# A change to a kernel

A Trainium2 kernel in raw Bass. Each change is traced through the code before it is run; then its result is given, and at the end why.

## The inputs

From the reference program:

~~~python
kernel_name = 'mk_cond_resid_d4_seqx_r8_3bb197'
~~~

The reference program's inputs, by name, type and shape:

~~~text
x: float32 [32, 32, 512]
itok_B_3_7: int32 [32]
itok_B_0_15: int32 [32]
itok_B_0_2: int32 [32]
itok_Bx16_0_63: int32 [32, 16]
itok_B_207_1644: int32 [32]
L0_cond_A: float32 [8, 512, 16]
L0_cond_B: float32 [8, 16, 512]
L1_cond_weight: float32 [16, 512, 512]
L2_cond_W: float32 [512, 512]
L2_cond_lora_A: float32 [5, 512, 32]
L2_cond_lora_B_w: float32 [512, 32]
L3_cond_Wq: float32 [4096, 512]
L3_cond_Wk: float32 [1024, 512]
L3_cond_Wv: float32 [1024, 512]
L3_cond_Wo: float32 [512, 4096]
L3_cond_q_norm_w: float32 [128]
L3_cond_k_norm_w: float32 [128]
L3_cond_k_cache: float32 [64, 32, 8, 128]
L3_cond_v_cache: float32 [64, 32, 8, 128]
~~~

## The kernel

This version passes the check below. Parts that the changes do not touch are left out, as marked.

~~~python
from contextlib import ExitStack
import concourse.bass as bass
from concourse import mybir
F32 = mybir.dt.float32
F32R = mybir.dt.float32r
BF16 = mybir.dt.bfloat16
F16 = mybir.dt.float16
I32 = mybir.dt.int32
I16 = mybir.dt.int16
ALU = mybir.AluOpType
ACT = mybir.ActivationFunctionType
ds = bass.ds
P = 128
B, S, DM = 32, 32, 512
T = B * S
KC = DM // P
TC = T // 512
TT = T // P
BPT = P // S
BPC = 512 // S
HD = 128
HQ, HK = 32, 8
REP = HQ // HK
HALVES = 2
KVH = HK // HALVES
QH = HQ // HALVES
PAGES, PSIZE, NPP = 64, 32, 16
L = NPP * PSIZE
KEYS = L + S
KPAD = 640
KCH = KPAD // P
VCH = L // P
SLOTS = KVH + QH
BLK = 6
OBLK = 4
NBLK = BLK + OBLK
# ... lines 37 to 44 stand in the diff
EPS = 1e-6
SCALE = HD ** -0.5
NEG = -1e30
# ... lines 48 to 55 left out
C_N = C_FREQ + HD // 2
def build(nc, a, out):
    with ExitStack() as ctx:
# ... lines 59 to 62 left out
        x_t = sb("x_t", [P, KC, T])
        x_hi = sb("x_hi", [P, KC, T], F32R)
        x_lo = sb("x_lo", [P, KC, T], F32R)
        rope_c = sb("rope_c", [P, 2, TT, HD])
        rope_s = sb("rope_s", [P, 2, TT, HD])
# ... lines 68 to 70 left out
        len_b = sb("len_b", [P, B + 1])
        v_rows = sb("v_rows", [P, HALVES, B, VCH], I16)
        k_rows = sb("k_rows", [P, HALVES, B, PPP], I16)
        v_idx = sb("v_idx", [P, 2, VCH], I32)
        k_idx = sb("k_idx", [P, 2, PPP], I32)
        ids_row = sb("ids_row", [1, B], I32)
        pages_row = sb("pages_row", [1, B, NPP], I32)
        stat = sb("stat", [P, 2, 6, 4])
        SQ, VAR, INV, Y0, NT, RSTD = range(6)
# ... lines 80 to 82 left out
        at = [-(-nc.sbuf_base // 32) * 32]
        def place(name, shape, dt=F32, p=P):
            t = nc.alloc_sbuf_tensor_at(name, [p] + shape, dt, offset=at[0])
            size = mybir.dt.size(dt)
            for n in shape:
                size *= n
            at[0] += -(-size // 32) * 32
            return t
        store_at = at[0]
        qk = place("qk", [B, SLOTS, S])
        region = at[0]
        at[0] = store_at
        ids0 = place("ids0", [B], I32)
        ids2 = place("ids2", [B], I32)
        mask0 = place("mask0", [B])
        mask2 = place("mask2", [B])
        mask24 = place("mask24", [B])
        lens = place("lens", [B], I32)
        len_tok = place("len_tok", [TT], I32)
        pos = place("pos", [TT])
        bt_v = place("bt_v", [B, VCH], I32)
        bt_k = place("bt_k", [B, PPP], I32)
        norm_w = place("norm_w", [2, HD])
        iota_f = place("iota_f", [L])
        ang = place("ang", [TT, HD // 2])
        cyc = place("cyc", [TT, HD // 2])
        turns = place("turns", [TT, HD // 2])
        sin_t = place("sin_t", [TT, HD // 2])
        sin_h = place("sin_h", [TT, HD // 2])
        cos_t = place("cos_t", [TT, HD // 2])
        at[0] = region
        w_exp = place("w_exp", [4, KC, DM])
# ... lines 115 to 117 left out
        w2a = place("w2a", [KC, N2 * R2])
        w2b = place("w2b", [DM])
        low = place("low", [T])
# ... lines 121 to 128 stand in the diff
        r_out = place("r_out", [2, 512])
        b_sq = place("b_sq", [512])
        at[0] = work
# ... lines 132 to 145 stand in the diff
        w0_in, w2_in = sem("w0_in"), sem("w2_in")
        exp_in = [sem(f"exp_in{s}") for s in range(4)]
        w_in_done = sem("w_in_done")
        q_in = [sem(f"q_in{p}") for p in range(2)]
# ... lines 150 to 161 left out
        l1_done, l1_added = sem("l1_done"), sem("l1_added")
        l2_low_done, l2_low_masked, l2_done, l2_added = (
            sem("l2_low_done"), sem("l2_low_masked"), sem("l2_done"), sem("l2_added"))
        x_hi_ready, x_lo_ready = sem("x_hi_ready"), sem("x_lo_ready")
        w_hi_done, w_lo_done = sem("w_hi_done"), sem("w_lo_done")
        proj_done, sq_done, var_done, inv_done, y0_done = (
            sem("proj_done"), sem("sq_done"), sem("var_done"), sem("inv_done"), sem("y0_done"))
        newton, rstd_done, roped, summed, rn_done = (
            sem("newton"), sem("rstd_done"), sem("roped"), sem("summed"), sem("rn_done"))
        qk_turned, qk_stored, v_copied = sem("qk_turned"), sem("qk_stored"), sem("v_copied")
        v_padded, idx_copied, mask_done = sem("v_padded"), sem("idx_copied"), sem("mask_done")
        s_done, max_done, exp_done, p_turned = (
            sem("s_done"), sem("max_done"), sem("exp_done"), sem("p_turned"))
        pt_a, pt_b, pv_done, inv_l, o_norm, o_turned, o_stored = (
            sem("pt_a"), sem("pt_b"), sem("pv_done"), sem("inv_l"), sem("o_norm"),
# ... lines 177 to 186 stand in the diff
            for p in range(2):
                eng.wait_ge(v_stored[p], 64 * g + 64)
        def settle(eng):
            eng.sem_inc(settled, 1)
        @block.sync
        def _(sp):
            sp.dma_start(ids_row[:], a["ids1"].unsqueeze(0)).then_inc(ids_in, 16)
            sp.dma_start(x_t[:, :, chunk(0)], a["x_t"][:, :, chunk(0)]).then_inc(x_in[0], 16)
            sp.dma_start(w0b[:], a["l0_b"]).then_inc(w0_in, 16)
            sp.dma_start(w0a[:], a["l0_a"]).then_inc(w0_in, 16)
            sp.dma_start(x_t[:, :, chunk(1)], a["x_t"][:, :, chunk(1)]).then_inc(x_in[1], 16)
            sp.wait_ge(ids_in, 16)
            def load_expert(b, s):
                e = sp.value_load(ids_row[0:1, ds(b, 1)], min_val=0, max_val=15)
                if not isinstance(b, int):
                    sp.wait_ge(l1_done, b - 3)
                sp.dma_start(w_exp[:, s], a["l1_w"][ds(e, 1)].rearrange("e p k n -> p (e k) n")
                             ).then_inc(exp_in[s], 16)
            for s in range(4):
                load_expert(s, s)
            sp.dma_start(w2[:], a["l2_w"]).then_inc(w2_in, 16)
            sp.dma_start(w2a[:], a["l2_a"]).then_inc(w2_in, 16)
            for r in range(P // R2):
                sp.dma_start(w2b[R2 * r:R2 * (r + 1)], a["l2_b"]).then_inc(w2_in, 16)
            with sp.Fori(1, B // 4) as i:
                for s in range(4):
# ... lines 213 to 255 stand in the diff
                    load_block(NBLK * g + j)
            for c in range(TC):
                for oc in range(KC):
                    sp.wait_ge(d_added, ADD_AHEAD + 8 * (HALVES - 1) + KC * c + oc + 1)
                    sp.dma_start(out[:, oc, chunk(c)], x_t[:, oc, chunk(c)]).then_inc(out_stored, 16)
# ... lines 261 to 270 stand in the diff
            def qk_tile(g, j, t, first, par):
                m = 8 * j + t
                pool.wait_ge(roped, QKT * g + m + 1)
                c4 = r_cos[:, t % 2].rearrange("p (h d) -> p h d", h=4)
                s4 = r_sin[:, t % 2].rearrange("p (h d) -> p h d", h=4)
                half = HD // 2
# ... lines 277 to 297 stand in the diff
                n = B * g + b
                row = k_rows[:, :].rearrange("p g b c -> p (g b) c")
                nc.gpsimd.tensor_copy(k_idx[:, p], row[:, ds(n, 1)]).then_inc(idx_copied, 1)
                pool.wait_ge(idx_copied, 2 * n + 1)
# ... lines 302 to 308 stand in the diff
                row = v_rows[:, :].rearrange("p g b c -> p (g b) c")
                nc.gpsimd.tensor_copy(v_idx[:, p], row[:, ds(n, 1)]).then_inc(idx_copied, 1)
                pool.wait_ge(idx_copied, 2 * n + 2)
# ... lines 312 to 341 stand in the diff
            act.dma_start(ids0[:], a["ids0"].partition_broadcast(P)).then_inc(const_in, 16)
            act.dma_start(ids2[:], a["ids2"].partition_broadcast(P)).then_inc(const_in, 16)
            act.dma_start(lens[:], a["lens"].partition_broadcast(P)).then_inc(setup_in, 16)
            for q in range(4):
                rows = slice(32 * q, 32 * (q + 1))
                act.dma_start(len_tok[rows], a["lens_q"][q].partition_broadcast(S)).then_inc(setup_in, 16)
# ... lines 348 to 355 left out
            nc.scalar.activation(sin_h[:], ang[:], ACT.Sin, scale=0.5).then_inc(sin_ready, 1)
            for c in range(TC):
                for kc in range(KC):
# ... lines 359 to 365 stand in the diff
            def store_qk(g, m, j, t):
                act.wait_ge(qk_turned, QKT * g + m + 1)
                nc.scalar.copy(
                    qk[:, BPT * t:BPT * (t + 1), ds(4 * j, 4), :],
                    ps[:, 4 + t % 2].rearrange("p (h b s) -> p b h s", h=4, b=BPT)
                ).then_inc(qk_stored, 1)
            def qk_tile(g, j, t, first, par):
                m = 8 * j + t
                act.wait_ge(proj_done, 48 * g + m + 1)
                if not (first and t == 0):
                    act.wait_ge(sq_done, QKT * g + m)
                for h in range(4):
                    ins = nc.scalar.activation(b_sq[:, tile(h)], ps[:, t % 4, tile(h)], ACT.Square,
                                               accum_out=stat[:, t % 2, SQ, h:h + 1])
                ins.then_inc(sq_done, 1)
                act.wait_ge(inv_done, QKT * g + m + 1)
                if not (first and t < 2):
                    act.wait_ge(rstd_done, QKT * g + m - 1)
                nc.scalar.activation(stat[:, t % 2, Y0], stat[:, t % 2, INV], ACT.Sqrt).then_inc(y0_done, 1)
                if t >= 2:
# ... lines 386 to 393 stand in the diff
                    act.wait_ge(p_turned, UNITS * g + s - 1)
                nc.scalar.activation(pr[:, c % 2, 0:KEYS], sm[:, c % 2], ACT.Exp,
                                     bias=sm_min[:, c % 2:c % 2 + 1], scale=-1.0,
                                     accum_out=row_sum[:, c % 2:c % 2 + 1]).then_inc(exp_done, 1)
            def copy_pt(g, s, c):
# ... lines 399 to 401 left out
                nc.scalar.copy(pt[:, c % 2, PTA * P:KPAD], ps[:, 5, 0:KPAD - PTA * P]).then_inc(pt_b, 1)
            def store_o(g, b, s):
                act.wait_ge(o_turned, UNITS * g + s + 1)
                nc.scalar.copy(qk[:, ds(b, 1), KVH:SLOTS, :].rearrange("p b h t -> p (b h t)"),
                               ps[:, 7, :]).then_inc(o_stored, 1)
            def unit_step(g, i, e, c):
                s = 8 * i + e
                if c < UNITS:
                    exp_unit(g, s, c)
                if c >= 4 and c % 4 == 2 and c >= 6:
                    store_o(g, 2 * i + (e // 4 - 1), s - 3)
                if 1 <= c <= UNITS:
# ... lines 414 to 420 stand in the diff
                with act.Fori(0, 2) as i:
                    for e in range(2):
                        for t in range(TT):
                            qk_tile(g, 2 * i + (1 + e), t, False, 1 - e)
                for t in range(TT):
                    if t < 2:
                        store_qk(g, QKT - 2 + t, 4, 6 + t)
                        act.wait_ge(summed, QKT * g + QKT - 1 + t)
                    else:
# ... lines 430 to 436 stand in the diff
                    for e in range(8):
                        unit_step(g, i, e, 8 + e)
                for e in range(3):
                    unit_step(g, UNITS // 8, e, UNITS + e)
                act.wait_ge(o_stored, B * g + B)
# ... lines 442 to 448 stand in the diff
                                k = 4 * e + 2 * c + pair
                                act.wait_ge(d_done, 16 * g + 8 * i + k + D_AHEAD - 1)
                                nc.scalar.copy(
                                    o_hi[:, pair].rearrange("p h (b t) -> p b h t", t=S),
                                    qk[:, 16 * c:16 * (c + 1), ds(8 * i + (KVH + 4 * e + 2 * pair), 2), :]
                                ).then_inc(o_hi_ready, 1)
        @block.vector
        def _(dve):
# ... lines 457 to 462 stand in the diff
                ins.then_inc(setup, 1)
                dve.wait_ge(setup, steps[0])
# ... lines 465 to 468 left out
            nc.vector.tensor_scalar(mask2[:], ids2[:], col(C_P32), 0.5, ALU.is_equal, ALU.mult)
            nc.vector.tensor_scalar(mask24[:], ids2[:], 4.0, 0.5, ALU.is_equal,
                                    ALU.mult).then_inc(masks_ready, 1)
            dve.wait_ge(masks_ready, 1)
            def per_seq(ap, n=16):
                return ap.unsqueeze(2).to_broadcast([ap.shape[0], n, S])
            def seqs(ap):
                return ap.rearrange("p (b t) -> p b t", t=S)
            for c in range(TC):
                dve.wait_ge(l0_low_done, c + 1)
                nc.vector.tensor_tensor(seqs(low[:, chunk(c)]), seqs(ps[:, c]),
                                        per_seq(mask0[:, 16 * c:16 * c + 16]),
                                        ALU.mult).then_inc(l0_low_masked, 1)
            def add_to_x(bank, oc, c, done):
                nc.vector.tensor_tensor(x_t[:, oc, chunk(c)], x_t[:, oc, chunk(c)], ps[:, bank],
                                        ALU.add).then_inc(done, 1)
            for c in range(TC):
                for oc in range(KC):
                    dve.wait_ge(l0_done, KC * c + oc + 1)
                    add_to_x((2 + KC * c + oc) % 8, oc, c, l0_added)
            dve.wait_ge(setup_in, 16 * 14)
            nc.vector.tensor_scalar(pos[:], len_tok[:], col(C_M32), None, ALU.add).then_inc(setup, 1)
            steps[0] += 1
            nc.vector.tensor_copy(len_b[:, 0:B], lens[:])
            nc.vector.memset(len_b[:, B:B + 1], 0.0)
            nc.vector.tensor_copy(iota16[:], iota_f[:])
            nc.vector.tensor_scalar(v_rows[:, 0], bt_v[:], float(PSIZE), col(C_M32), ALU.mult, ALU.add)
            nc.vector.tensor_scalar(k_rows[:, 0], bt_k[:], float(P), col(C_P), ALU.mult, ALU.add)
            dve.wait_ge(setup, 1)
            link(nc.vector.tensor_tensor(
                ang[:], pos[:].unsqueeze(2).to_broadcast([P, TT, HD // 2]),
                consts[:, C_FREQ:C_N].unsqueeze(1).to_broadcast([P, TT, HD // 2]), ALU.mult))
            nc.vector.tensor_scalar(v_rows[:, 1], v_rows[:, 0], float(PAGES * PSIZE), None, ALU.add)
            nc.vector.tensor_scalar(k_rows[:, 1], k_rows[:, 0], float(PAGES * P), None, ALU.add)
            link(nc.vector.tensor_scalar(cyc[:], ang[:], 1.0 / TWO_PI, ROUND, ALU.mult, ALU.add))
            link(nc.vector.tensor_scalar(turns[:], cyc[:], ROUND, None, ALU.subtract))
# ... lines 505 to 515 stand in the diff
                                        per_seq(mask2[:, 16 * c:16 * c + 16]), ALU.mult)
                dve.wait_ge(l2_low_done, 2 * c + 2)
                nc.vector.tensor_tensor(seqs(low4[:, chunk(c)]), seqs(ps[0:R2, 5]),
                                        per_seq(mask24[0:R2, 16 * c:16 * c + 16]),
                                        ALU.mult).then_inc(l2_low_masked, 1)
                dve.wait_ge(l2_done, c + 1)
                for oc in range(KC):
                    add_to_x(oc, oc, c, l2_added)
                for kc in range(KC):
                    dve.wait_ge(x_hi_ready, KC * c + kc + 1)
                    nc.vector.tensor_tensor(x_lo[:, kc, chunk(c)], x_t[:, kc, chunk(c)],
                                            x_hi[:, kc, chunk(c)].bitcast(F32),
                                            ALU.subtract).then_inc(x_lo_ready, 1)
            def rope_tables():
                dve.wait_ge(sin_ready, 1)
                link(nc.vector.tensor_tensor(cos_t[:], sin_h[:], sin_h[:], ALU.mult))
                link(nc.vector.tensor_scalar(cos_t[:], cos_t[:], -2.0, 1.0, ALU.mult, ALU.add))
                half = HD // 2
                for n in range(2):
                    for h in range(2):
                        cols = slice(half * h, half * (h + 1))
                        w = norm_w[:, n, cols].unsqueeze(1).to_broadcast([P, TT, half])
                        nc.vector.tensor_tensor(rope_c[:, n, :, cols], cos_t[:], w, ALU.mult)
# ... lines 539 to 547 stand in the diff
            def heads(ap):
                return ap.rearrange("p (h d) -> p h d", h=4)
            def scale_tile(g, m, t, first):
                dve.wait_ge(summed, QKT * g + m + 1)
                dve.wait_ge(rstd_done, QKT * g + m + 1)
                if not (first and t < 2):
                    dve.wait_ge(qk_turned, QKT * g + m - 1)
                p = t % 2
# ... lines 556 to 561 stand in the diff
                dve.wait_ge(sq_done, QKT * g + m + 1)
                nc.vector.tensor_scalar(stat[:, p, VAR], stat[:, p, SQ], 1.0 / HD, EPS,
                                        ALU.mult, ALU.add).then_inc(var_done, 1)
                dve.wait_ge(var_done, QKT * g + m + 1)
                nc.vector.reciprocal(stat[:, p, INV], stat[:, p, VAR]).then_inc(inv_done, 1)
                if not (first and t < 2):
                    dve.wait_ge(rn_done, QKT * g + m - 1)
                for dst, tab in ((r_cos, rope_c), (r_sin, rope_s)):
# ... lines 570 to 575 stand in the diff
                if not first:
                    dve.wait_ge(max_done, UNITS * g + 4 * b - 4)
                nc.vector.tensor_scalar(mask[:, p, 0:L], iota16[:], len_b[:, ds(b, 1)], NEG,
                                        ALU.is_ge, ALU.mult).then_inc(mask_done, 1)
            def unit_step(g, i, e, c):
# ... lines 581 to 587 left out
                if c < UNITS:
                    b = 2 * i + e // 4
                    if e % 4 == 0:
                        dve.wait_ge(mask_done, (B + 1) * g + b + 1)
# ... lines 592 to 598 stand in the diff
                        batch_mask(g, b + 1, 1 - e // 4, c < 4)
                if 2 <= c < UNITS + 2:
# ... lines 601 to 604 left out
                    nc.vector.tensor_scalar(o_sb[:, p], ps[:, 6, 0:P], row_inv[:, p:p + 1], None,
                                            ALU.mult).then_inc(o_norm, 1)
                if 1 <= c <= UNITS:
# ... lines 608 to 610 left out
                    nc.vector.tensor_copy(pt[:, 1 - p, 0:PTA * P], ps[:, 4, 0:PTA * P]).then_inc(pt_a, 1)
            with dve.Fori(0, HALVES) as g:
                for t in range(TT):
                    qk_tile(g, 0, t, True, 0)
                with dve.Fori(0, 2) as i:
                    for e in range(2):
# ... lines 617 to 623 stand in the diff
                batch_mask(g, 0, 0, True)
                for c in range(8):
                    unit_step(g, 0, c, c)
                with dve.Fori(1, UNITS // 8) as i:
# ... lines 628 to 631 left out
                with dve.Fori(0, 2) as i:
                    for e in range(2):
                        for c in range(TC):
                            for pair in range(2):
                                dve.wait_ge(o_hi_ready, 16 * g + 8 * i + 4 * e + 2 * c + pair + 1)
                                nc.vector.tensor_tensor(
                                    o_lo[:, pair].rearrange("p h (b t) -> p b h t", t=S),
                                    qk[:, 16 * c:16 * (c + 1), ds(8 * i + (KVH + 4 * e + 2 * pair), 2), :],
                                    o_hi[:, pair].bitcast(F32).rearrange("p h (b t) -> p b h t", t=S),
                                    ALU.subtract).then_inc(o_lo_ready, 1)
                dve.wait_ge(d_done, 16 * g + 16 + D_AHEAD)
                for c in range(TC):
                    for oc in range(KC):
                        add_to_x(KC * c + oc, oc, c, d_added)
        @block.tensor
        def _(pe):
            def mm(o, lhsT, rhs, start, stop):
                return nc.tensor.matmul(o, lhsT, rhs, start=start, stop=stop)
            pe.wait_ge(w0_in, 32)
            for c in range(TC):
                pe.wait_ge(x_in[c], 16)
                for kc in range(KC):
                    ins = mm(ps[:, c], w0b[:, kc], x_t[:, kc, chunk(c)], kc == 0, kc == KC - 1)
                ins.then_inc(l0_low_done, 1)
            for c in range(TC):
                pe.wait_ge(l0_low_masked, TC if c else 1)
# ... lines 658 to 681 stand in the diff
                else:
                    pe.wait_ge(l2_added, KC)
                for n, (cols, o) in enumerate(((slice(0, P), ps[:, 4]), (slice(P, N2 * R2), ps[0:R2, 5]))):
                    for kc in range(KC):
                        ins = mm(o, w2a[:, kc, cols], x_t[:, kc, chunk(c)], kc == 0, kc == KC - 1)
                    ins.then_inc(l2_low_done, 1)
                for oc in range(KC):
                    for kc in range(KC):
                        mm(ps[:, oc], w2[:, kc, tile(oc)], x_t[:, kc, chunk(c)], kc == 0, False)
                pe.wait_ge(l2_low_masked, c + 1)
                for oc in range(KC):
                    mm(ps[:, oc], w2b[:, tile(oc)], low[:, chunk(c)], False, False)
                    ins = mm(ps[:, oc], w2b[0:R2, tile(oc)], low4[:, chunk(c)], False, True)
                ins.then_inc(l2_done, 1)
            pe.wait_ge(x_lo_ready, TC * KC)
            def project(t, par):
                for kc in range(KC):
                    for n, (x, w) in enumerate(((x_hi, w_hi), (x_hi, w_lo), (x_lo, w_hi))):
                        ins = mm(ps[:, t % 4], x[:, kc, tile(t)], w[par][:, chunk(kc)],
                                 kc == 0 and n == 0, kc == KC - 1 and n == 2)
                ins.then_inc(proj_done, 1)
            def turn_qk(g, m, t, first):
                pe.wait_ge(rn_done, QKT * g + m + 1)
                if not (first and t < 2):
                    pe.wait_ge(qk_stored, QKT * g + m - 1)
                for h in range(4):
# ... lines 708 to 714 stand in the diff
                        pe.wait_ge(roped, QKT * g + m - 3)
                    project(t, par)
                    if t >= 2:
                        turn_qk(g, m - 2, t - 2, first)
                    elif not first:
                        turn_qk(g, m - 2, t + 6, False)
# ... lines 721 to 734 stand in the diff
                pe.wait_ge(pt_b, UNITS * g + s + 1)
                if k == 0:
                    pe.wait_ge(v_in[b2], 16 * VCH * nth_v[0] + 16 * VCH)
                    pe.wait_ge(vn_in[b2], 16 * nth_v[0] + 16)
# ... lines 739 to 745 stand in the diff
                pe.wait_ge(o_norm, UNITS * g + s + 1)
                if e % 4 == 0 and c >= 4:
                    pe.wait_ge(o_stored, B * g + b)
                nc.tensor.transpose(ps[:, 7, tile(e % 4)], o_sb[:, c % 2], ident).then_inc(o_turned, 1)
            def turn_p(g, s, c):
# ... lines 751 to 754 left out
                for ch in range(KCH):
                    o = ps[:, 4, tile(ch)] if ch < PTA else ps[:, 5, tile(ch - PTA)]
                    ins = nc.tensor.transpose(o, pr[:, c % 2, tile(ch)], ident)
                ins.then_inc(p_turned, 1)
            nth, nth_v = [0], [0]
            def unit_step(g, i, e, c):
                s = 8 * i + e
                nth[0] = 16 * g + i
# ... lines 763 to 771 left out
            with pe.Fori(0, HALVES) as g:
                pe.wait_ge(d_added, 8 * g + ADD_AHEAD)
                block_of(g, 0, 0, True)
# ... lines 775 to 781 stand in the diff
                    else:
                        pe.wait_ge(v_copied, 8 * g + t - 3)
                    project(t, 1)
                    if t < 2:
                        turn_qk(g, QKT - 2 + t, 6 + t, False)
                for c in range(8):
                    unit_step(g, 0, c, c)
                with pe.Fori(1, UNITS // 8) as i:
                    for e in range(8):
                        unit_step(g, i, e, 8 + e)
                for e in range(3):
# ... lines 793 to 799 stand in the diff
                            for h in range(2):
                                for oc in range(KC):
                                    cols = slice(512 * (2 * pair + h) + P * oc, 512 * (2 * pair + h) + P * (oc + 1))
                                    for n, (w, o) in enumerate(((w_hi, o_hi), (w_hi, o_lo), (w_lo, o_hi))):
                                        ins = mm(ps[:, KC * c + oc], w[par][:, cols], o[:, pair, h],
                                                 q == 0 and pair == 0 and h == 0 and n == 0,
                                                 q == OBLK - 1 and pair == 1 and h == 1 and n == 2)
                            ins.then_inc(d_done, 1)
def kernel(x, itok_B_3_7, itok_B_0_15, itok_B_0_2, itok_Bx16_0_63, itok_B_207_1644,
# ... lines 809 to 817 left out
    def blocks(w, g, n):
        w = np.asarray(w)[g * n * 512:(g + 1) * n * 512]
        return [fold(w[512 * j:512 * (j + 1)]).reshape(P, BW) for j in range(n)]
    wo = np.asarray(L3_cond_Wo).reshape(DM, HALVES, OBLK, 4, HD).transpose(1, 2, 4, 3, 0)
    l3_w = []
    for g in range(HALVES):
        l3_w += blocks(L3_cond_Wk, g, 1) + blocks(L3_cond_Wq, g, OBLK) + blocks(L3_cond_Wv, g, 1)
        l3_w += [wo[g, j].reshape(P, BW) for j in range(OBLK)]
    kc = np.asarray(L3_cond_k_cache).reshape(PAGES, PSIZE, HALVES, KVH, HD).transpose(2, 0, 4, 3, 1)
    kc = np.ascontiguousarray(kc)
    vc = np.asarray(L3_cond_v_cache).reshape(PAGES, PSIZE, HALVES, KVH * HD).transpose(2, 0, 1, 3)
# ... lines 829 to 858 left out
    a["v_new"] = nc.dram_tensor("v_new_dram", [HALVES * B, S, KVH * HD], F32, kind="Internal").ap()
# ... lines 860 to 864 left out
~~~

## The check

Each version is built for the chip and then run in the instruction-level simulator with its race detector on. The run must end, and the outputs must be finite and agree with the reference within bounds. A version can fail by a data race, a semaphore race, a deadlock, NaN or inf, wrong values, a read of memory that it has not written, or a refusal by the build. The simulator fills memory that was never written with NaN and refuses most reads of bytes that still belong to an earlier tile.

## Change 1, to the kernel above

~~~diff
--- before.py
+++ after.py
@@ -37,8 +37,10 @@
 BW = KC * 512
 QKT = 5 * TT
 UNITS = B * KVH
-SPP = 12
+SPP = 13
 PPP = NPP - SPP
+PIECES = 8
+PW = BW // PIECES
 PTA = 3
 R0, N0 = 16, 8
 R2, N2 = 32, 5
@@ -121,8 +123,9 @@
         low4 = place("low4", [T], p=R2)
         at[0] = region
         w_in = place("w_in", [BW])
-        w_hi = place("w_hi", [BW], F32R), place("w_hi1", [BW], F32R)
-        w_lo = place("w_lo", [BW], F32R), place("w_lo1", [BW], F32R)
+        w_hi0, w_lo0 = place("w_hi0", [BW], F32R), place("w_lo0", [BW], F32R)
+        w_hi1, w_lo1 = place("w_hi1", [BW], F32R), place("w_lo1", [BW], F32R)
+        w_hi, w_lo = (w_hi0, w_hi1), (w_lo0, w_lo1)
         work = at[0]
         r_cos = place("r_cos", [2, 512])
         r_sin = place("r_sin", [2, 512])
@@ -132,14 +135,21 @@
         o_hi = place("o_hi", [2, 2, 512], F32R)
         o_lo = place("o_lo", [2, 2, 512], F32R)
         at[0] = region
-        k_buf = place("k_buf", [2, NPP, KVH, S])
-        v_buf = place("v_buf", [2, KCH, KVH * HD])
-        qk_st = place("qk_st", [2, SLOTS, S])
-        sm = place("sm", [2, KEYS])
-        pr = place("pr", [2, KPAD])
-        pt = place("pt", [2, KPAD])
-        o_sb = place("o_sb", [2, P])
-        mask = place("mask", [2, KEYS], BF16)
+        k_buf, v_buf, qk_st = [None] * 2, [None] * 2, [None] * 2
+        for p in range(2):
+            k_buf[p] = place(f"k_buf{p}", [NPP + 1, KVH, S])
+            v_buf[p] = place(f"v_buf{p}", [KCH, KVH * HD])
+            qk_st[p] = place(f"qk_st{p}", [QH, S])
+            if p == 0:
+                assert at[0] <= region + 3 * 4 * BW
+                sm = place("sm", [2, KEYS])
+                pr = place("pr", [2, KPAD])
+                pt = place("pt", [2, KPAD])
+                o_sb = place("o_sb", [2, P])
+                mask = place("mask", [2, KEYS], BF16)
+                assert at[0] <= work
+        KA = NPP // 2 + 1
+        SC = 512 - KA * S
         ps = ctx.enter_context(nc.psum_tensor("ps", [P, 8, 512], F32))
         ids_in, const_in, setup_in = sem("ids_in"), sem("const_in"), sem("setup_in")
         x_in = [sem(f"x_in{c}") for c in range(TC)]
@@ -177,10 +187,15 @@
             sem("o_turned"), sem("o_stored"))
         o_hi_ready, o_lo_ready, d_done, d_added = (
             sem("o_hi_ready"), sem("o_lo_ready"), sem("d_done"), sem("d_added"))
-        D_AHEAD, ADD_AHEAD, LO_AHEAD = 8, 8, 4
+        L1_AHEAD = 8
+        D_AHEAD, ADD_AHEAD, LO_AHEAD = 8, 8, PIECES
         block = ctx.enter_context(nc.Block())
         def chunk(c):
             return slice(512 * c, 512 * (c + 1))
+        def piece(q):
+            return slice(PW * q, PW * (q + 1))
+        def pieces_at(t):
+            return [t - 2] if 2 <= t < 6 else [2 * t - 8, 2 * t - 7] if t >= 6 else []
         def tile(t):
             return slice(P * t, P * (t + 1))
         def b_done(eng, g):
@@ -213,43 +228,57 @@
                     load_expert(4 * i + s, s)
             sp.wait_ge(l1_done, B)
             def load_block(n):
-                sp.wait_ge(w_lo_done, 4 * n + LO_AHEAD)
+                sp.wait_ge(w_lo_done, PIECES * n + LO_AHEAD)
                 sp.dma_start(w_in[:], a["l3_w"][ds(n, 1)].rearrange("n p w -> p (n w)")
                              ).then_inc(w_in_done, 16)
-            def load_batch(g, b, p, first):
-                settle(sp)
+            def load_keys(g, b, p, free=None):
                 pages = nc.values_load_multi_w_load_instructions(
                     pages_row[0:1, ds(b, 1), 0:SPP], engines=[mybir.EngineType.SP], min_val=0,
                     max_val=PAGES - 1, skip_runtime_bounds_check_because="ids of cache pages")[1]
-                if not first:
-                    sp.wait_ge(s_done, UNITS * g + 4 * b - 4)
-                sp.dma_start(qk_st[:, p], qk[:, ds(b, 1)].rearrange("p b h t -> p (b h) t")
+                if free is not None:
+                    sp.wait_ge(s_done, free)
+                sp.dma_start(qk_st[p][:], qk[:, ds(b, 1), KVH:SLOTS].rearrange("p b h t -> p (b h) t")
+                             ).then_inc(q_in[p], 16)
+                sp.dma_start(k_buf[p][:, NPP], qk[:, ds(b, 1), 0:KVH].rearrange("p b h t -> p (b h) t")
                              ).then_inc(q_in[p], 16)
                 for j in range(SPP):
                     sp.dma_start(
-                        k_buf[:, p, j],
+                        k_buf[p][:, j],
                         a["k_t"][ds(PAGES * g + pages[j], 1)].rearrange("n p h t -> p (n h) t")
                     ).then_inc(k_in[p], 16)
+            def load_values(g, b, p, first):
                 if first:
-                    sp.wait_ge(v_padded, 2 * g + 2)
+                    sp.wait_ge(v_padded, 2 * g + (p + 1))
+                    b_done(sp, g)
                 else:
                     sp.wait_ge(pv_done, UNITS * g + 4 * b - 4)
-                sp.dma_start(v_buf[0:S, p, VCH], a["v_new"][ds(B * g + b, 1)].rearrange("n t w -> (n t) w")
+                sp.dma_start(v_buf[p][0:S, VCH], a["v_new"][ds(B * g + b, 1)].rearrange("n t w -> (n t) w")
                              ).then_inc(vn_in[p], 16)
             with sp.Fori(0, HALVES) as g:
                 with sp.Fori(0, BLK) as j:
                     load_block(NBLK * g + j)
-                for t in range(TT):
+                def store_v(t):
                     sp.wait_ge(v_copied, 8 * g + (t + 1))
                     sp.dma_start(
                         a["v_new"][ds(B * g + BPT * t, BPT)].rearrange("n t w -> (n t) w"),
                         r_sin[:, t % 2]).then_inc(v_stored[t % 2], 16)
-                b_done(sp, g)
-                for b in range(2):
-                    load_batch(g, b, b, True)
+                sp.wait_ge(proj_done, 48 * g + QKT)
+                sp.wait_ge(w_lo_done, PIECES * (NBLK * g + BLK) + LO_AHEAD)
+                sp.wait_ge(qk_stored, QKT * g + QKT)
+                for t in range(2):
+                    store_v(t)
+                load_keys(g, 0, 0)
+                for t in range(2, TT):
+                    store_v(t)
+                load_values(g, 0, 0, True)
+                load_keys(g, 1, 1)
+                load_values(g, 1, 1, True)
                 with sp.Fori(1, B // 2) as i:
                     for p in range(2):
-                        load_batch(g, 2 * i + p, p, False)
+                        b = 2 * i + p
+                        settle(sp)
+                        load_keys(g, b, p, free=UNITS * g + 4 * b - 4)
+                        load_values(g, b, p, False)
                 sp.wait_ge(o_stored, B * g + B)
                 settle(sp)
                 with sp.Fori(BLK, NBLK) as j:
@@ -261,10 +290,10 @@
             sp.wait_ge(out_stored, 16 * TC * KC)
         @block.gpsimd
         def _(pool):
-            def split_low(g, j, part):
+            def split_low(j, part):
                 n, par = j
-                cols = chunk(part)
-                pool.wait_ge(w_hi_done, 4 * n + (part + 1))
+                cols = piece(part)
+                pool.wait_ge(w_hi_done, PIECES * n + (part + 1))
                 nc.gpsimd.tensor_tensor(w_lo[par][:, cols], w_in[:, cols],
                                         w_hi[par][:, cols].bitcast(F32),
                                         ALU.subtract).then_inc(w_lo_done, 1)
@@ -277,21 +306,8 @@
                 nc.gpsimd.tensor_tensor(c4[:, :, 0:half], c4[:, :, 0:half], s4[:, :, half:HD], ALU.add)
                 nc.gpsimd.tensor_tensor(c4[:, :, half:HD], c4[:, :, half:HD], s4[:, :, 0:half],
                                         ALU.add).then_inc(summed, 1)
-                pool.wait_ge(y0_done, QKT * g + m + 1)
-                y, v = stat[:, t % 2, Y0], stat[:, t % 2, VAR]
-                w, r = stat[:, t % 2, NT], stat[:, t % 2, RSTD]
-                nc.gpsimd.tensor_tensor(w, y, y, ALU.mult).then_inc(newton, 1)
-                pool.wait_ge(newton, 3 * (QKT * g + m) + 1)
-                nc.gpsimd.tensor_tensor(w, w, v, ALU.mult).then_inc(newton, 1)
-                pool.wait_ge(newton, 3 * (QKT * g + m) + 2)
-                settle(pool)
-                nc.gpsimd.tensor_scalar(w, w, -0.5, 1.5, ALU.mult, ALU.add).then_inc(newton, 1)
-                pool.wait_ge(newton, 3 * (QKT * g + m) + 3)
-                if not (first and t < 2):
-                    pool.wait_ge(rn_done, QKT * g + m - 1)
-                nc.gpsimd.tensor_tensor(r, y, w, ALU.mult).then_inc(rstd_done, 1)
-                if 3 <= t < 7:
-                    split_low(g, (NBLK * g + j + 1, 1 - par), t - 3)
+                for part in pieces_at(t):
+                    split_low((NBLK * g + j + 1, 1 - par), part)
             def fetch(g, b, p, first):
                 if not first:
                     pool.wait_ge(s_done, UNITS * g + 4 * b - 4)
@@ -302,7 +318,7 @@
                 settle(pool)
                 for j in range(PPP):
                     pool.indirect_dma_start(
-                        k_buf[:, p, SPP + j].rearrange("p h t -> p (h t)"), None, a["k_rows"],
+                        k_buf[p][:, SPP + j].rearrange("p h t -> p (h t)"), None, a["k_rows"],
                         bass.IndirectOffsetOnAxis(k_idx[:, p, j:j + 1], 0)).then_inc(k_in2[p], 16)
                 if not first:
                     pool.wait_ge(pv_done, UNITS * g + 4 * b - 4)
@@ -312,30 +328,32 @@
                 settle(pool)
                 for c in range(VCH):
                     pool.indirect_dma_start(
-                        v_buf[:, p, c], None, a["v_rows"],
+                        v_buf[p][:, c], None, a["v_rows"],
                         bass.IndirectOffsetOnAxis(v_idx[:, p, c:c + 1], 0)).then_inc(v_in[p], 16)
             with pool.Fori(0, HALVES) as g:
-                for part in range(4):
-                    split_low(g, (NBLK * g, 0), part)
+                for part in range(PIECES):
+                    split_low((NBLK * g, 0), part)
                 for t in range(TT):
                     qk_tile(g, 0, t, True, 0)
                 with pool.Fori(0, 2) as i:
                     for e in range(2):
                         for t in range(TT):
                             qk_tile(g, 2 * i + (1 + e), t, False, 1 - e)
-                b_done(pool, g)
-                settle(pool)
                 for p in range(2):
-                    nc.gpsimd.memset(v_buf[:, p, VCH], 0.0).then_inc(v_padded, 1)
-                for b in range(2):
-                    fetch(g, b, b, True)
+                    if p == 0:
+                        pool.wait_ge(proj_done, 48 * g + QKT)
+                    else:
+                        b_done(pool, g)
+                    settle(pool)
+                    nc.gpsimd.memset(v_buf[p][:, VCH], 0.0).then_inc(v_padded, 1)
+                    fetch(g, p, p, True)
                 with pool.Fori(1, B // 2) as i:
                     for p in range(2):
                         fetch(g, 2 * i + p, p, False)
                 with pool.Fori(0, 2) as i:
                     for e in range(2):
-                        for part in range(4):
-                            split_low(g, (NBLK * g + BLK + 2 * i + e, e), part)
+                        for part in range(PIECES):
+                            split_low((NBLK * g + BLK + 2 * i + e, e), part)
         @block.scalar
         def _(act):
             act.dma_start(consts[:], a["consts"]).then_inc(const_in, 16)
@@ -359,7 +377,7 @@
                     act.wait_ge(l2_added, KC * c + kc + 1)
                     nc.scalar.copy(x_hi[:, kc, chunk(c)], x_t[:, kc, chunk(c)]).then_inc(x_hi_ready, 1)
             def split_high(n, par, part):
-                cols = chunk(part)
+                cols = piece(part)
                 if part == 0:
                     act.wait_ge(w_in_done, 16 * n + 16)
                 nc.scalar.copy(w_hi[par][:, cols], w_in[:, cols]).then_inc(w_hi_done, 1)
@@ -386,8 +404,8 @@
                     store_qk(g, m - 2, j, t - 2)
                 elif not first:
                     store_qk(g, m - 2, j - 1, t + 6)
-                if 3 <= t < 7:
-                    split_high(NBLK * g + j + 1, 1 - par, t - 3)
+                for part in pieces_at(t):
+                    split_high(NBLK * g + j + 1, 1 - par, part)
             def exp_unit(g, s, c):
                 act.wait_ge(max_done, UNITS * g + s + 1)
                 if c >= 2:
@@ -414,7 +432,7 @@
                     copy_pt(g, s - 1, c - 1)
             with act.Fori(0, HALVES) as g:
                 act.wait_ge(d_done, 16 * g + 4)
-                for part in range(4):
+                for part in range(PIECES):
                     split_high(NBLK * g, 0, part)
                 for t in range(TT):
                     qk_tile(g, 0, t, True, 0)
@@ -430,7 +448,6 @@
                         act.wait_ge(v_stored[t % 2], 64 * g + 16 * (t // 2))
                     act.wait_ge(proj_done, 48 * g + QKT + t + 1)
                     nc.scalar.copy(r_sin[:, t % 2], ps[:, t % 4]).then_inc(v_copied, 1)
-                b_done(act, g)
                 for c in range(8):
                     unit_step(g, 0, c, c)
                 with act.Fori(1, UNITS // 8) as i:
@@ -442,7 +459,7 @@
                 with act.Fori(0, 2) as i:
                     for e in range(2):
                         act.wait_ge(d_done, 16 * g + 8 * i + 4 * e + D_AHEAD - 4)
-                        for part in range(4):
+                        for part in range(PIECES):
                             split_high(NBLK * g + BLK + 2 * i + e, e, part)
                         for c in range(TC):
                             for pair in range(2):
@@ -457,6 +474,7 @@
             dve.sem_inc(d_done, D_AHEAD)
             dve.sem_inc(d_added, ADD_AHEAD)
             dve.sem_inc(w_lo_done, LO_AHEAD)
+            dve.sem_inc(l1_added, L1_AHEAD)
             steps = [0]
             def link(ins):
                 steps[0] += 1
@@ -505,11 +523,10 @@
             for part in (PI_A, PI_B, PI_C):
                 link(nc.vector.scalar_tensor_tensor(ang[:], turns[:], -part, ang[:], ALU.mult, ALU.add))
             nc.vector.tensor_scalar(ang[:], ang[:], PI_IN, -PI_IN, ALU.min, ALU.max).then_inc(rad_ready, 1)
-            def add_l1(b, s):
-                dve.wait_ge(l1_done, b + 1)
+            def add_l1(b, s, par):
                 cols = x_t[:, :, ds(S * b, S)]
-                nc.vector.tensor_tensor(cols, cols, ps[:, 4 + s, 0:KC * S].rearrange("p (k t) -> p k t", k=KC),
-                                        ALU.add).then_inc(l1_added, 1)
+                own = ps[:, 4 - 4 * par + s].rearrange("p (k t) -> p k t", k=KC)[:, :, S * s:S * (s + 1)]
+                nc.vector.tensor_tensor(cols, cols, own, ALU.add).then_inc(l1_added, 1)
             def layer2(c):
                 dve.wait_ge(l2_low_done, 2 * c + 1)
                 nc.vector.tensor_tensor(seqs(low[:, chunk(c)]), seqs(ps[:, 4]),
@@ -539,9 +556,11 @@
                         nc.vector.scalar_tensor_tensor(rope_s[:, n, :, cols], sin_t[:], 1.0 - 2.0 * h, w,
                                                        ALU.mult, ALU.mult)
             for c in range(TC):
-                with dve.Fori(0, 4) as i:
-                    for s in range(4):
-                        add_l1(4 * i + (16 * c + s), s)
+                with dve.Fori(0, 2) as i:
+                    for par in range(2):
+                        dve.wait_ge(l1_done, 8 * i + (16 * c + 4 * par + 4))
+                        for s in range(4):
+                            add_l1(8 * i + (16 * c + 4 * par + s), s, par)
                 if c == 0:
                     rope_tables()
                 layer2(c)
@@ -556,6 +575,17 @@
                 nc.vector.tensor_tensor(
                     heads(r_out[:, p]), heads(r_cos[:, p]),
                     stat[:, p, RSTD].unsqueeze(2).to_broadcast([P, 4, HD]), ALU.mult).then_inc(rn_done, 1)
+            def newton_step(g, m, t):
+                dve.wait_ge(y0_done, QKT * g + m + 1)
+                y, v = stat[:, t % 2, Y0], stat[:, t % 2, VAR]
+                w, r = stat[:, t % 2, NT], stat[:, t % 2, RSTD]
+                nc.vector.tensor_tensor(w, y, y, ALU.mult).then_inc(newton, 1)
+                dve.wait_ge(newton, 3 * (QKT * g + m) + 1)
+                nc.vector.tensor_tensor(w, w, v, ALU.mult).then_inc(newton, 1)
+                dve.wait_ge(newton, 3 * (QKT * g + m) + 2)
+                nc.vector.tensor_scalar(w, w, -0.5, 1.5, ALU.mult, ALU.add).then_inc(newton, 1)
+                dve.wait_ge(newton, 3 * (QKT * g + m) + 3)
+                nc.vector.tensor_tensor(r, y, w, ALU.mult).then_inc(rstd_done, 1)
             def qk_tile(g, j, t, first, n):
                 m = 8 * j + t
                 p = t % 2
@@ -570,6 +600,7 @@
                     ins = nc.vector.tensor_tensor(heads(dst[:, p]), heads(ps[:, t % 4]),
                                                   tab[:, n, t].unsqueeze(1).to_broadcast([P, 4, HD]), ALU.mult)
                 ins.then_inc(roped, 1)
+                newton_step(g, m, t)
                 if not (first and t == 0):
                     scale_tile(g, m - 1, (t - 1) % 8, first and t - 1 < 2)
             def batch_mask(g, b, p, first):
@@ -592,7 +623,7 @@
                     dve.wait_ge(s_done, UNITS * g + s + 1)
                     settle(dve)
                     nc.vector.tensor_tensor_reduce(
-                        out=sm[:, p], in0=ps[:, 2 * p:2 * p + 2].rearrange("p b n -> p (b n)")[:, 0:KEYS],
+                        out=sm[:, p], in0=ps[:, 2 * p:2 * p + 2].rearrange("p b n -> p (b n)")[:, SC:SC + KEYS],
                         in1=mask[:, e // 4], scale=-SCALE, scalar=BIG, op0=ALU.add, op1=ALU.min,
                         accum_out=sm_min[:, p:p + 1]).then_inc(max_done, 1)
                     if e % 4 == 2:
@@ -617,7 +648,7 @@
                         for t in range(TT):
                             qk_tile(g, 2 * i + (1 + e), t, False, 1)
                 scale_tile(g, QKT - 1, 7, False)
-                b_done(dve, g)
+                dve.wait_ge(proj_done, 48 * g + 48)
                 settle(dve)
                 nc.vector.memset(pr[:, :, KEYS:KPAD], 0.0)
                 nc.vector.memset(mask[:, :, L:KEYS], 0.0)
@@ -658,24 +689,25 @@
                 for oc in range(KC):
                     mm(ps[:, (2 + KC * c + oc) % 8], w0a[:, tile(oc)], low[:, chunk(c)], True,
                        True).then_inc(l0_done, 1)
-            def expert(b, s):
-                pe.wait_ge(exp_in[s], 4 * b + (16 - 4 * s))
+            def expert(t, s, par):
+                b = 4 * t + s
+                pe.wait_ge(exp_in[s], 16 * t + 16)
+                pe.wait_ge(l1_added, b + 1)
                 for oc in range(KC):
                     for kc in range(KC):
-                        ins = mm(ps[:, 4 + s, S * oc:S * (oc + 1)], w_exp[:, s, kc, tile(oc)],
-                                 x_t[:, kc, ds(S * b, S)], kc == 0, kc == KC - 1)
+                        ins = mm(ps[:, 4 - 4 * par + s, tile(oc)], w_exp[:, s, kc, tile(oc)],
+                                 x_t[:, kc, ds(P * t, P)], kc == 0, kc == KC - 1)
                 ins.then_inc(l1_done, 1)
             pe.wait_ge(l0_added, TC * KC)
             for c in range(TC):
-                for s in range(4):
-                    if c:
-                        pe.wait_ge(l2_low_masked, c)
-                    expert(16 * c + s, s)
-                with pe.Fori(1, 4) as i:
-                    for s in range(4):
-                        pe.wait_ge(l1_added, 4 * i + (16 * c + s - 3))
-                        expert(4 * i + (16 * c + s), s)
-                pe.wait_ge(l1_added, 16 * (c + 1))
+                if c:
+                    pe.wait_ge(l2_low_masked, c)
+                    pe.wait_ge(l2_added, KC * c)
+                with pe.Fori(0, 2) as i:
+                    for par in range(2):
+                        for s in range(4):
+                            expert(2 * i + (4 * c + par), s, par)
+                pe.wait_ge(l1_added, 16 * (c + 1) + L1_AHEAD)
                 if c == 0:
                     pe.wait_ge(w2_in, 16 * 6)
                     pe.wait_ge(l0_added, TC * KC)
@@ -708,7 +740,7 @@
                     ins = nc.tensor.transpose(ps[:, 4 + t % 2, tile(h)], r_out[:, t % 2, tile(h)], ident)
                 ins.then_inc(qk_turned, 1)
             def block_of(g, j, par, first):
-                pe.wait_ge(w_lo_done, 4 * (NBLK * g + j) + 4 + LO_AHEAD)
+                pe.wait_ge(w_lo_done, PIECES * (NBLK * g + j + 1) + LO_AHEAD)
                 for t in range(TT):
                     m = 8 * j + t
                     if not (first and t < 4):
@@ -721,14 +753,15 @@
             def scores(g, s, c, e):
                 p, b2, k = c % 2, e // 4, e % 4
                 if k == 0:
-                    pe.wait_ge(q_in[b2], 16 * nth[0] + 16)
+                    pe.wait_ge(q_in[b2], 32 * nth[0] + 32)
                     pe.wait_ge(k_in[b2], 16 * SPP * nth[0] + 16 * SPP)
                     pe.wait_ge(k_in2[b2], 16 * PPP * nth[0] + 16 * PPP)
                 if c >= 2:
                     pe.wait_ge(max_done, UNITS * g + s - 1)
-                q = qk_st[:, b2, KVH + REP * k:KVH + REP * (k + 1), :].rearrange("p h t -> p (h t)")
-                mm(ps[:, 2 * p], q, k_buf[:, b2, :, k, :], True, True)
-                mm(ps[:, 2 * p + 1, 0:S], q, qk_st[:, b2, k], True, True).then_inc(s_done, 1)
+                q = qk_st[b2][:, REP * k:REP * (k + 1), :].rearrange("p h t -> p (h t)")
+                mm(ps[:, 2 * p, SC:512], q, k_buf[b2][:, 0:KA, k], True, True)
+                mm(ps[:, 2 * p + 1, 0:KEYS - KA * S], q, k_buf[b2][:, KA:NPP + 1, k], True,
+                   True).then_inc(s_done, 1)
             def values(g, s, c, e):
                 p, b2, k = c % 2, e // 4, e % 4
                 pe.wait_ge(pt_a, UNITS * g + s + 1)
@@ -739,7 +772,7 @@
                 if c >= 1:
                     pe.wait_ge(o_norm, UNITS * g + s)
                 for ch in range(KCH):
-                    ins = mm(ps[:, 6, 0:P], pt[:, p, tile(ch)], v_buf[:, b2, ch, HD * k:HD * (k + 1)],
+                    ins = mm(ps[:, 6, 0:P], pt[:, p, tile(ch)], v_buf[b2][:, ch, HD * k:HD * (k + 1)],
                              ch == 0, ch == KCH - 1)
                 ins.then_inc(pv_done, 1)
             def turn_o(g, s, c, e, b):
@@ -775,7 +808,7 @@
                 with pe.Fori(0, 2) as i:
                     for e in range(2):
                         block_of(g, 2 * i + (1 + e), 1 - e, False)
-                pe.wait_ge(w_lo_done, 4 * (NBLK * g + 5) + 4 + LO_AHEAD)
+                pe.wait_ge(w_lo_done, PIECES * (NBLK * g + BLK) + LO_AHEAD)
                 for t in range(TT):
                     if t < 4:
                         pe.wait_ge(roped, QKT * g + QKT + t - 3)
@@ -793,7 +826,7 @@
                     unit_step(g, UNITS // 8, e, UNITS + e)
                 for q in range(OBLK):
                     par = q % 2
-                    pe.wait_ge(w_lo_done, 4 * (NBLK * g + BLK + q) + 4 + LO_AHEAD)
+                    pe.wait_ge(w_lo_done, PIECES * (NBLK * g + BLK + q + 1) + LO_AHEAD)
                     for c in range(TC):
                         for pair in range(2):
                             pe.wait_ge(o_lo_ready, 16 * g + 4 * q + 2 * c + pair + 1)
~~~

### Trace

**Step 1, the hunks in order.**
- Constants: SPP 13, PPP 3, PIECES 8, PW 256.
- Weights placed as w_in, w_hi0, w_lo0, w_hi1, w_lo1. Attention buffers split per parity, batch 0 at `region`, batch 1 after `mask`. New KA, SC.
- L1_AHEAD 8, LO_AHEAD 8, `piece`, `pieces_at`.
- SP: `load_batch` split into `load_keys` and `load_values`; the new keys go into k_buf slot 16; q_in rises 32 per batch; batch 0 keys load between V stores.
- Pool: split_low by piece; Newton removed; memset and fetch of parity 0 before `b_done`.
- ACT: split_high by piece; `b_done(act, g)` removed.
- DVE: l1_added seeded; add_l1 by tile; newton_step; scores read at SC; `b_done` becomes proj_done 48.
- PE: expert over 128 columns with eight banks; scores as 288 + 256 columns; piece counts.

**Step 2, places in SBUF.** BW is 2048 floats, 8192 bytes. Relative to region: w_in 0, w_hi0 8192, w_lo0 16384, w_hi1 24576, w_lo1 32768, work 40960.

k_buf0 takes 17·512 = 8704, v_buf0 10240 to 18944, qk_st0 2048 to 20992; the first assert allows 24576. Then sm ends at 25344, pr 30464, pt 35584, o_sb 36608, mask 38784, below work. k_buf1 ends at 47488, v_buf1 at 57728, qk_st1 at 59776. The old layout summed to 16384 + 20480 + 5120 + 17792 = 59776, so the end is unchanged.

**Step 3, are batch 0 loads safe over the weights?** k_buf0, v_buf0 and qk_st0 cover w_in, w_hi0 and part of w_lo0. Block 5, V, uses `project(t, 1)`, hence w_hi1 and w_lo1. SP waits `proj_done, 48 * g + QKT`, so block 4 has left w_hi0 and w_lo0. It also waits w_lo_done at 8(10g+6)+8, so w_in is split, and qk_stored 40g+40, so qk is whole. Pool's DMA into slots 13 to 15 lies in w_in; its own last split precedes the index copy and `idx_copied` wait. These writes are ordered.

**Step 4, parity 1.** k_buf1 and v_buf1 cover the tail of w_lo1, r_cos, r_sin, r_out and b_sq. Pool calls `b_done` first; SP reaches load_keys(g,1,1) after the `b_done` in load_values(g,0,0). All eight v_stored imply all copies and projections, and the turns of m=38 and 39 are earlier on PE. v_padded: parity 0 needs 2g+1, parity 1 needs 2g+2, the order of the memsets. No gap here.

**Step 5, expert layer.** Tile 0 uses banks 4 to 7, tile 1 banks 0 to 3. For b=8, `l1_added, b + 1` is 9, less the seed 8, so add 0 is done and bank 4 is free. The middle case b=12 needs add 4, bank 0; b=31 needs add 23. Each expert reads all 128 columns of its tile, but the adds wait `8 * i + (16 * c + 4 * par + 4)`, the four experts of that tile. `own` picks columns 32s of each 128-column group. At c=1, l2_added 4 and l2_low_masked 1 free banks 0 to 5. The experts hold.

**Step 6, pieces and Newton.** pieces_at gives 0,1,2,3 at t=2..5, then 4,5 and 6,7: eight. block_of waits 8(n+1)+8; load_block n waits 8n+8, so block n-1 is split. ACT overwrites the other pair at t≥2 after proj_done of this block, so PE has left it.

newton_step on DVE waits y0_done m+1; ACT's square root needs inv_done m+1, incremented earlier on DVE, and rstd_done m-1. No cycle. Each dependent VectorE step has a `newton` wait, which the Trainium skill's VectorE page requires, since it says program order does not make same-engine reads after writes safe. scale_tile waits rstd_done too.

**Step 7, score shapes.** KA is 9, SC is 224. The first matmul fills bank 2p columns 224..511 (288), the second bank 2p+1 columns 0..255. DVE reads 224..767 of the pair: 544 contiguous. Each matmul stays in one bank. q_in[b2] needs 32(nth+1), matching two DMAs. q indexes REP·k in the 16 query slots.

**Step 8, deadlock in the V phase.** SP waits qk_stored 40 before the first V store. ACT issues stores 38 and 39 at t=0,1 and needs no v_stored there; PE's turns run at t=0,1. At t=2 ACT needs the store of tile 0, which SP issues before load_keys. It runs through.

**Step 9, PSUM at the change from V to scores.** V tile t goes to bank t%4 and ACT reads it by `nc.scalar.copy(r_sin[:, t % 2], ps[:, t % 4]).then_inc(v_copied, 1)`. Tiles 4,5,6,7 lie in banks 0,1,2,3. PE's last wait is at t=7: `pe.wait_ge(v_copied, 8 * g + t - 3)`, 8g+4, which covers tiles 0 to 3 only. PE then turns to unit_step(g,0,0,0), whose scores write banks 0 and 1, and c=1, whose scores write banks 2 and 3.

Which wait orders these writes after the copies of tiles 4 to 7? For c=0 scores waits q_in[0], k_in[0] and k_in2[0]; max_done starts at c≥2. Before the change the loads came after `b_done`, so all eight copies were implied. Now load_keys(g,0,0) follows store_v(0) and store_v(1), hence v_copied ≥ 8g+2. Pool's fetch(g,0,0) follows `proj_done, 48 * g + QKT` only. Neither carries v_copied 8g+5 or later. DVE's proj_done 48 reaches PE only after the scores of c=1, and says nothing of ACT's copies.

So PE's write of bank 0 is unordered with ACT's read of tile 4 there, bank 1 with tile 5, and for c=1 banks 2 and 3 with tiles 6 and 7. At c=1, k=1 adds no load wait. The body of PE's unit_step between its nth lines and the Fori is left out; the printed scores and loop hold no such wait. The Trainium skill's PSUM page says TensorE writing and ScalarE reading one bank and quadrant together collide, and that PSUM must be guarded by semaphore per bank.

**Step 10, the rest.** Values use bank 6, turn_o bank 7, turn_p banks 4 and 5 after exp_done, which follows ACT's stores of those banks. ACT's pr writes over w_hi1 follow its proj_done 48 wait. The return to load_block(6) follows o_stored. Nothing further.

**Step 11, weighing.** The missing order in step 9 holds on every schedule as a relation, even where the key loads would happen to finish late. Nothing else found would stop the run sooner. The forecast is a data race on PSUM banks 0 to 3 between the first scores and ACT's copies of the last V tiles, subject to the unseen lines of unit_step.

Verdict before the run: it fails with a data race (chance of passing: 14 in 100).

### Result

The version failed with a data race.

~~~text
PsumBankConflict: PSUM bank conflict (core 0): Activation READ(ps) and the earlier PE WRITE(ps) both use PSUM bank 0, partitions 0-31, and nothing orders them: the earlier instruction is PE instruction #1329 and engine Activation is only synchronized with PE instructions through #1292.
Prior Instruction I-5847 :  PE Matmult wait:S[k_in20]>=R[PE_tmp_5844] out=[dt.float32@ps_set+224:[[4096, 128], [1, 288]]] in=[dt.float32@k_buf0_87_set:[[2176, 128], [128, 9], [1, 32]], dt.float32@qk_st0_89_set:[[512, 128], [1, 128]]] start_tensor_calc=True stop_tensor_calc=True tile_size=(128, 128) tile_position=(0, 0) 
Current Instruction I-2468 : ACT TensorCopy wait:S[proj_done]>=R[Activation_tmp_2465] out=[dt.float32@r_sin_82_set:[[1024, 128], [1, 512]]] in=[dt.float32@ps_set:[[4096, 128], [1, 512]]]  update:S[v_copied]++1
~~~

## Trying a fix

Step 9 of the trace found this fault: the score matmul into `ps+224`, PE instruction #1329, held only by `k_in20`, precedes ACT's copy of V tile 4 from bank 0, and ACT is synchronized with PE only through #1292. PE needs `v_copied` at 8g+8 before its first scores.

~~~diff
--- before.py
+++ after.py
@@ -818,4 +818,5 @@
                     if t < 2:
                         turn_qk(g, QKT - 2 + t, 6 + t, False)
+                pe.wait_ge(v_copied, 8 * g + 8)
                 for c in range(8):
                     unit_step(g, 0, c, c)
~~~

The wait puts all eight ACT reads of banks 0 to 3 before PE's first score write, and the early loads stay early. ACT reaches 8g+8 without any score: it needs only PE's projections and SP's V stores, and the first `load_keys` waits for neither. Later `v_copied` increments follow PE's next projections. The risk left is a second race at the handover that this one hid, in the removed `b_done` waits or in omitted lines. Chance of passing: 84 in 100.

The patched version passed the check.

The run confirms that the wait orders the copies before the scores in the check; the patched version was not run on a chip. It cures the fault but over-orders: c=0 needs 8g+6, not 8g+8, since its scores write banks 0 and 1 alone. A graded wait in `scores` would also do. "Held only by `k_in20`" is false: `q_in` and `k_in` are awaited too. "Needs only" omits `qk_turned` and `summed`. "Waits for neither" is wrong if it means projections and V work: the first `load_keys` follows SP's waits for `proj_done` at 48g+40 and, through `store_v`, for `v_copied` at 8g+2. Neither of these needs the new wait or a score of the same pass.

## Why change 1 failed

In the passing kernel SP and Pool called `b_done` before any attention load, so the load semaphores that PE awaited carried all the V copies with them. After the change, the copy of tile 4 even needs the store of tile 2, which SP issues only after the key loads.

The rule is the checker's, with the Trainium skill's PSUM page behind it. A chip can be harmed too, unless the copies happen to end first: a collision, or scores copied out in V rows (not run).

The trace in hindsight. Step 9 decided it and holds: it found the short wait and showed that the moved key loads no longer carry the later copies. The recount agrees: 8 - 1 - 3 = 4 copies waited for, and SC = 512 - 9·32 = 224, the column offset in the message. The result settles the doubt about PE's left-out unit_step lines for c=0: they do not order that copy before that matmul. That the copy is of tile 4 follows from the waits. The pairs in banks 1 to 3 are not named by the message; for banks 2 and 3 the claim rests on those left-out lines. The patched version covers all four banks with one wait, so its pass does not test them apart. Step 10's "after exp_done" for turn_p likely rests on left-out lines as well.

To carry over. When loads are moved ahead of a barrier, list every order that their completion semaphores carried for other engines, including reuse of PSUM banks that the loads never touch, and check that the consumer's remaining waits cover, directly or through other engines, the last use of each bank by another engine.
